# A change to a kernel

A Trainium2 kernel in raw Bass. Each change is traced through the code before it is run; then its result is given, and at the end why.

## The inputs

The reference program's inputs, by name, type and shape:

~~~text
L0_attn_x: float32 [8, 512, 128]
L0_attn_w_qkv: float32 [128, 3072]
L0_attn_w_o: float32 [1024, 128]
L0_attn_log_p: float32 [16, 1, 1]
L0_attn_log_a: float32 [16, 1, 1]
L0_attn_w1: float32 [32, 32]
L0_attn_b1: float32 [32]
L0_attn_w2: float32 [32, 16]
L0_attn_b2: float32 [16]
L0_ffn_Wm: float32 [128, 128]
L0_ffn_bm: float32 [128]
L0_ffn_expert_emb: float32 [16, 16]
L0_ffn_W1: float32 [16, 16, 64]
L0_ffn_b1: float32 [16, 64]
L0_ffn_W2: float32 [16, 64, 16]
L0_ffn_b2: float32 [16, 16]
L0_ffn_Wo: float32 [128, 128]
L0_ffn_bo: float32 [128]
~~~

## The kernel

This version passes the check below. Parts that the changes do not touch are left out, as marked.

~~~python
from contextlib import ExitStack
import numpy as np
import concourse.bass as bass
from concourse import mybir
F32 = mybir.dt.float32
F32R = mybir.dt.float32r
ALU = mybir.AluOpType
ACT = mybir.ActivationFunctionType
AX = mybir.AxisListType.X
P = 128
B, L, D = 8, 512, 128
ROWS = B * L
BLOCKS = ROWS // P
H, HD = 16, 64
C = 2 * H
PAIRS = H // 2
QB = L // P
# ... lines 18 to 24 stand in the diff
CH = 512
CHUNKS = ROWS // CH
EPS = 1e-5
MASKED = -1e30
def shape_constants():
    f = np.float32
    inv_freq = (f(1.0) / np.power(f(10000.0), np.arange(0, HD, 2, dtype=f) / f(HD))).astype(f)
    freqs = np.outer(np.arange(L, dtype=f), inv_freq).astype(f)
    emb = np.concatenate([freqs, freqs], -1)
    cos, sin = np.cos(emb).astype(f).T, np.sin(emb).astype(f).T
    sign = np.where(np.arange(HD) < HD // 2, f(-1), f(1))[:, None]
    cols = np.arange(L) - (L - TQ)
    dist = (np.arange(P) // H)[:, None] - cols[None]
# ... lines 38 to 40 left out
    for s in range(S):
        for half in range(2):
            want = s * E + half * (E // 2) + k // SD
            sel[want, s, half, k] = 1
    return {
        "c_ident": np.eye(P, dtype=f),
        "c_cos": np.concatenate([cos, cos]),
        "c_sin": np.concatenate([sin * sign, sin * sign]),
# ... lines 49 to 53 left out
def norm_and_gates(nc, x, Wm, bm, emb, c, xnT_dram, gT_dram):
    with ExitStack() as ctx:
        def sb(name, shape, dt=F32):
            return ctx.enter_context(nc.sbuf_tensor(name, shape, dt))
        def ps(name, shape):
            return ctx.enter_context(nc.psum_tensor(name, shape, F32))
        def sem(name):
            return ctx.enter_context(nc.semaphore(name))
        G = BLOCKS * S
        x_all = sb("x_all", [P, BLOCKS, D])
        ident = sb("n_ident", [P, P])
# ... lines 65 to 71 left out
        xT = sb("n_xT", [P, CH])
        hT = sb("n_hT", [P, CH])
        logit = sb("logit", [P, G, E])
        ex = sb("ex", [P, G, E])
        t1 = sb("t1", [P, G, E])
        first = sb("first", [P, G, E])
        red = sb("red", [P, 6, G])
        gT = sb("n_gT", [P, CH])
        pT = ps("n_pT", [P, CH])
# ... lines 81 to 85 left out
        x_loaded = sem("x_loaded")
# ... lines 87 to 104 left out
        bc = lambda a: a.unsqueeze(2).broadcast_to([P, G, E])
        block = ctx.enter_context(nc.Block())
        @block.sync
        def _(sp):
            sp.sem_inc(xT_stored, 16)
            sp.sem_inc(gT_stored, 16)
            sp.dma_start(x_all[:], x.rearrange("(k p) n -> p k n", p=P)).then_inc(x_loaded, 16)
            sp.dma_start(ident[:], c["c_ident"]).then_inc(consts, 16)
# ... lines 113 to 118 left out
            with sp.Fori(0, CHUNKS) as i:
                sp.wait_ge(xT_ready, i + 2)
                sp.dma_start(xnT_dram[i], xT[:]).then_inc(xT_stored, 16)
# ... lines 122 to 130 left out
        def _(dve):
# ... lines 132 to 136 left out
            dve.sem_inc(lg_ready, 1)
            dve.wait_ge(x_loaded, 16)
# ... lines 139 to 142 left out
            link(nc.vector.tensor_tensor(mean, stats[:, :, 1], stats[:, :, 4], ALU.add))
            link(nc.vector.tensor_tensor(dm, stats[:, :, 1], stats[:, :, 4], ALU.subtract))
            link(nc.vector.tensor_tensor(dm, dm, dm, ALU.mult))
            link(nc.vector.tensor_tensor(var, stats[:, :, 2], stats[:, :, 5], ALU.add))
            link(nc.vector.tensor_scalar(var, var, 1.0 / D, EPS, ALU.mult, ALU.add))
            nc.vector.scalar_tensor_tensor(out=var, in0=dm, scalar=0.25, in1=var, op0=ALU.mult,
                                           op1=ALU.add).then_inc(var_ready, 1)
            dve.wait_ge(std_ready, 1)
            link(nc.vector.reciprocal(rstd, rstd))
            link(nc.vector.scalar_tensor_tensor(out=nmr, in0=mean, scalar=-0.5, in1=rstd, op0=ALU.mult,
                                                op1=ALU.mult))
            with dve.Fori(0, CHUNKS) as i:
                dve.wait_ge(xT_psum, i + 1)
                for j in range(4):
                    last = nc.vector.tensor_scalar(xn[:, j, :], x_all[:, i * 4 + j, :],
                                                   small[:, 3, bass.ds(i * 4 + j, 1)],
                                                   small[:, 4, bass.ds(i * 4 + j, 1)], ALU.mult, ALU.add)
                last.then_inc(xn_ready, 1)
# ... lines 161 to 164 left out
            rmax, ridx, rmax2, ridx2, rsum, rinv = (red[:, j, :] for j in range(6))
            erev_b = erev[:].unsqueeze(1).broadcast_to([P, G, E])
# ... lines 167 to 169 left out
            link(nc.vector.scalar_tensor_tensor(out=t1[:], in0=logit[:], scalar=0.0, in1=erev_b,
                                                op0=ALU.is_equal, op1=ALU.mult))
            link(nc.vector.tensor_reduce(ridx, t1[:], AX, ALU.max))
            link(nc.vector.tensor_tensor(first[:], t1[:], bc(ridx), ALU.is_equal))
            dve.wait_ge(ex_ready, 1)
            link(nc.vector.scalar_tensor_tensor(out=logit[:], in0=first[:], scalar=MASKED, in1=logit[:],
                                                op0=ALU.mult, op1=ALU.add))
            link(nc.vector.tensor_reduce(rmax2, logit[:], AX, ALU.max))
            link(nc.vector.tensor_tensor(t1[:], logit[:], bc(rmax2), ALU.is_equal))
# ... lines 179 to 185 left out
            nc.vector.tensor_tensor(ex[:], ex[:], bc(rinv), ALU.mult).then_inc(gates_ready, 1)
        @block.scalar
        def _(act):
            act.sem_inc(xT_ready, 1)
            act.sem_inc(hT_ready, 1)
# ... lines 191 to 193 left out
            with act.Fori(0, CHUNKS) as i:
                act.wait_ge(xT_stored, i * 16 + 16)
                act.wait_ge(xT_psum, i + 2)
                nc.scalar.activation(xT[:], pT[:], ACT.Copy).then_inc(xT_ready, 1)
                act.wait_ge(lg_psum, i + 1)
                act.wait_ge(hT_psum, i + 1)
                nc.scalar.activation(hT[:], pH[:], ACT.Identity, bias=bmc[:]).then_inc(hT_ready, 1)
            act.wait_ge(diff_ready, 1)
            nc.scalar.activation(ex[:], logit[:], ACT.Exp).then_inc(ex_ready, 1)
# ... lines 203 to 207 left out
        def _(pe):
            pe.sem_inc(xT_psum, 1)
            pe.sem_inc(lg_psum, 1)
            pe.wait_ge(consts, 16 * N_CONST)
            with pe.Fori(0, CHUNKS) as i:
                pe.wait_ge(xT_ready, i + 1)
                pe.wait_ge(xn_ready, i + 1)
                for j in range(4):
                    last = nc.tensor.transpose(pT[:, j * P:(j + 1) * P], xn[:, j, :], ident[:])
                last.then_inc(xT_psum, 1)
                pe.wait_ge(hT_ready, i + 1)
                pe.wait_ge(xT_ready, i + 2)
                nc.tensor.matmul(pH[:], wm[:], xT[:], start=True, stop=True).then_inc(hT_psum, 1)
                pe.wait_ge(lg_ready, i + 1)
                pe.wait_ge(hT_ready, i + 2)
                for j in range(4):
                    last = nc.tensor.matmul(pL[:, j * P:(j + 1) * P], hT[:, j * P:(j + 1) * P], emb_bd[:],
                                            start=True, stop=True)
                last.then_inc(lg_psum, 1)
            pe.wait_ge(gates_ready, 1)
            for i in range(CHUNKS):
                if i:
                    pe.wait_ge(gT_ready, i)
                for j in range(4):
                    k = 4 * i + j
                    last = nc.tensor.transpose(pG[:, j * P:(j + 1) * P],
                                               ex[:, k * S:(k + 1) * S, :].rearrange("p g e -> p (g e)"), ident[:])
                last.then_inc(gT_psum, 1)
def experts(nc, x, Wm, bm, W1, b1, W2, b2, Wo, bo, c, xnT_dram, gT_dram, xf_dram):
    with ExitStack() as ctx:
        def sb(name, shape, dt=F32):
            return ctx.enter_context(nc.sbuf_tensor(name, shape, dt))
        def ps(name, shape):
            return ctx.enter_context(nc.psum_tensor(name, shape, F32))
        def sem(name):
            return ctx.enter_context(nc.semaphore(name))
# ... lines 244 to 248 left out
        HB, AB = 2, 4
        ident = sb("e_ident", [P, P])
# ... lines 251 to 261 left out
        xT = sb("e_xT", [P, CH])
# ... lines 263 to 268 left out
        hid = sb("e_hid", [P, AB, CH])
# ... lines 270 to 291 left out
        up_done = sem("up_done")
        gelu_done = sem("e_gelu_done")
        down_done = sem("down_done")
# ... lines 295 to 311 left out
        def _(sp):
            sp.sem_inc(xf_stored, 16)
            sp.dma_start(xT[:], xnT_dram[0]).then_inc(xT_loaded, 16)
            sp.dma_start(gT[:], gT_dram[0]).then_inc(gT_loaded, 16)
            sp.dma_start(ident[:], c["c_ident"]).then_inc(consts, 16)
# ... lines 317 to 339 left out
            def chunk(n, par, last):
                if not last:
                    sp.wait_ge(t_psum, 4 * n + 4)
                    sp.dma_start(xT[:], xnT_dram[n + 1]).then_inc(xT_loaded, 16)
# ... lines 344 to 359 left out
        def _(act):
            act.sem_inc(gelu_done, HB)
            act.wait_ge(consts, 16 * N_CONST)
            def slots(n, k):
                act.wait_ge(tr_ready, 4 * n + k + 1)
                act.wait_ge(t_psum, 4 * n + k + 1)
                nc.scalar.activation(tt[:], p_m[:], ACT.Identity, bias=bm_rep[:, k:k + 1]).then_inc(t_ready, 1)
            for k in range(SP):
                slots(0, k)
            def chunk(n, par, last):
                for u in range(UNITS):
                    for q in range(EU):
                        j = EU * u + q
                        k = 64 * n + j
                        act.wait_ge(up_done, k + 1)
                        act.wait_ge(down_done, k + 1)
                        ep = (u % 2) * EU + q
                        nc.scalar.activation(hid[:, j % AB, :], p_hid[:, j % HB, :], ACT.Gelu,
                                             bias=b1c[:, ep:ep + 1]).then_inc(gelu_done, 1)
                    if not last and u % 2 == 0 and 2 <= u <= 8:
# ... lines 380 to 382 left out
        def _(dve):
            dve.sem_inc(tr_ready, 1)
            dve.sem_inc(g_ready, 2)
            dve.sem_inc(z_ready, 2)
            dve.sem_inc(yT_ready, 1)
            dve.sem_inc(xf_ready, 1)
# ... lines 389 to 391 left out
            for part in (1, 3):
                r = slice(part * Q, (part + 1) * Q)
                w = w1r[r].rearrange("p s e i -> p s (e i)")
                nc.vector.tensor_tensor(w, w1f[r], w.bitcast(F32), ALU.subtract).then_inc(weights, 1)
            def split_slots(n, par, k):
                if not isinstance(n, int) or n:
                    dve.wait_ge(up_done, 64 * n - 63)
# ... lines 399 to 414 left out
            def chunk(n, par, last):
                for u in range(UNITS):
# ... lines 417 to 420 left out
                    dve.wait_ge(down_done, 4 * g + 4 + AB)
                    dve.wait_ge(g_ready, g + 1 + 2)
                    nc.vector.scalar_tensor_tensor(out=z[:, u % 2, :], in0=p_eo[:, u % 2, :],
                                                   scalar=b2c[:, u % 2:u % 2 + 1], in1=gs[:, u % 2, :],
                                                   op0=ALU.add, op1=ALU.mult).then_inc(z_ready, 1)
                    if not last and u % 2 == 0 and 2 <= u <= 8:
                        split_slots(n + 1, 1 - par, u // 2 - 1)
                    if not last and u == 10:
# ... lines 429 to 431 left out
                nc.vector.tensor_scalar(yT[:], p_y[:], boc[:], None, ALU.add).then_inc(yT_ready, 1)
# ... lines 433 to 435 left out
                nc.vector.tensor_tensor(xf[:], p_m[:].rearrange("p (k n) -> p k n", n=D), xr[:], ALU.add)\
# ... lines 437 to 439 left out
        def _(pe):
            pe.sem_inc(down_done, AB)
            pe.sem_inc(wo_done, 2)
            pe.sem_inc(y_psum, 1)
            pe.wait_ge(consts, 16 * N_CONST)
            pe.wait_ge(weights, 3)
            def slots(n, k):
# ... lines 447 to 451 left out
                nc.tensor.matmul(p_m[:], wm_rep[:, k].rearrange("p a q -> p (a q)"), xT[:],
# ... lines 453 to 455 left out
            def chunk(n, par, last):
                pe.wait_ge(g_split, n + 1)
                pe.wait_ge(tr_ready, 4 * n + 4 + 1)
                def down(j):
                    u, q = divmod(j, EU)
                    if q == 0:
                        pe.wait_ge(z_ready, 16 * n + u + 1)
                    pe.wait_ge(gelu_done, 64 * n + j + 1 + HB)
                    nc.tensor.matmul(p_eo[q * 2 * SD:(q + 1) * 2 * SD, u % 2, :], w2p[:, (u % 2) * EU + q, :],
                                     hid[:, j % AB, :], start=True, stop=True).then_inc(down_done, 1)
# ... lines 466 to 471 left out
                for u in range(UNITS):
                    s = u // 2
                    for q in range(EU):
                        j = EU * u + q
                        pe.wait_ge(gelu_done, 64 * n + j + 1)
                        nc.tensor.matmul(p_hid[:, j % HB, :], w1r[:, s % 2, (u % 2) * EU + q, :],
                                         tr[:, par, s // 2, :], start=True, stop=True).then_inc(up_done, 1)
                        if j >= 2:
                            down(j - 2)
# ... lines 481 to 487 left out
                    if not last and u % 2 == 0 and 2 <= u <= 8:
                        slots(n + 1, u // 2 - 1)
                down(EU * UNITS - 2)
                down(EU * UNITS - 1)
                project(UNITS - 1)
                if not last:
                    pe.wait_ge(t_ready, 4 * n + 8)
                pe.wait_ge(yT_ready, n + 2)
                for k in range(CH // P):
                    last_t = nc.tensor.transpose(p_m[:, k * P:(k + 1) * P], yT[:, k * P:(k + 1) * P], ident[:])
                last_t.then_inc(y_psum, 1)
            over_chunks(pe, chunk)
def attention(nc, w_qkv, w_o, log_p, log_a, w1, b1, w2, b2, c, xnT_dram, xf_dram, out):
    with ExitStack() as ctx:
        def sb(name, shape, dt=F32):
            return ctx.enter_context(nc.sbuf_tensor(name, shape, dt))
        def ps(name, shape):
            return ctx.enter_context(nc.psum_tensor(name, shape, F32))
        def sem(name):
            return ctx.enter_context(nc.semaphore(name))
        HC = HALF * C
        HH = HALF * H
        ident = sb("a_ident", [P, P])
        wqkv = sb("wqkv", [D, 3 * H * HD])
        wo = sb("wo", [P, PAIRS, D])
        w_up = sb("w_up", [P, 2, HC])
        w_down = sb("w_down", [HC, HH])
        cols = sb("cols", [P, 12])
        cos = sb("cos", [P, L])
# ... lines 517 to 532 stand in the diff
        y = sb("y", [P, D])
        mx = sb("mx", [P, TILES])
# ... lines 535 to 542 stand in the diff
        p_up = ps("p_up", [P, 2, 2, L])
        p_down = ps("p_down", [P, 2, L])
        p_gap = ps("p_gap", [P, 2, L])
        zeroed = sem("a_zeroed")
        consts = sem("a_consts")
        pr_zeroed = sem("pr_zeroed")
        sp_abs = sem("sp_abs")
        sp_exp = sem("sp_exp")
        sp_ln = sem("sp_ln")
        sp_sum = sem("sp_sum")
        ker_ln = sem("ker_ln")
        ker_ready = sem("ker_ready")
        tables = sem("tables")
# ... lines 556 to 569 stand in the diff
        sc_ready = sem("sc_ready")
        logit_turn = sem("logit_turn")
        norm_turn = sem("norm_turn")
        load_turn = sem("load_turn")
        logit_done = sem("logit_done")
        nmx_ready = sem("nmx_ready")
        exp_done = sem("exp_done")
        rsum_ready = sem("rsum_ready")
        norm_done = sem("norm_done")
        gap_fill = sem("gap_fill")
        gap_read = sem("gap_read")
        y_stored = sem("y_stored")
        N_CONST = 7 + 2 * 2 * HALF + HALF + HALF + 3 * TQ
        PROLOGUE = 4 + H + 4
        def plan(last_batch):
            at, base = {}, 0
# ... lines 586 to 593 stand in the diff
        UNITS, PER_BATCH = plan(False)
        UNITS_LAST, _ = plan(True)
        def unit(b, ib, kind, k=0):
            at = (UNITS_LAST if isinstance(b, int) else UNITS)[ib, kind] + k
            return PER_BATCH * b + (PROLOGUE + at), at % 2
        assert PER_BATCH % 2 == 0 and PROLOGUE % 2 == 0
        def over_batches(eng, step):
            with eng.Fori(0, B - 1) as b:
                for ib in range(QB):
                    step(b, ib, False)
            for ib in range(QB):
                step(B - 1, ib, True)
        def ahead(b, ib, m):
# ... lines 607 to 615 stand in the diff
        @block.sync
        def _(sp):
            sp.dma_start(wqkv[:], w_qkv).then_inc(consts, 16)
            sp.dma_start(xT[:, 0, :], xnT_dram[0, :, 0:P]).then_inc(xT_loaded[0], 16)
            sp.dma_start(xT[:, 1, :], xnT_dram[0, :, P:2 * P]).then_inc(xT_loaded[1], 16)
            sp.dma_start(cos[:], c["c_cos"]).then_inc(consts, 16)
            sp.dma_start(sin[:], c["c_sin"]).then_inc(consts, 16)
            sp.dma_start(dist, c["c_dist"]).then_inc(consts, 16)
            sp.dma_start(mask, c["c_mask"]).then_inc(consts, 16)
            sp.dma_start(ident[:], c["c_ident"]).then_inc(consts, 16)
            for i in range(TQ):
                r = slice(i * H, (i + 1) * H)
                sp.dma_start(cols[r, 0:1], log_p).then_inc(consts, 16)
                sp.dma_start(cols[r, 1:2], log_a).then_inc(consts, 16)
                sp.dma_start(cols[r, 2:3], b2.rearrange("(n a) -> n a", a=1)).then_inc(consts, 16)
            sp.wait_ge(zeroed, 1)
            for i in range(HALF):
                sp.dma_start(cols[i * C:(i + 1) * C, 3:4], b1.rearrange("(n a) -> n a", a=1)).then_inc(consts, 16)
                sp.dma_start(w_down[i * C:(i + 1) * C, i * H:(i + 1) * H], w2).then_inc(consts, 16)
                for half in range(2):
                    for kind in range(2):
                        r = HH * (half ^ kind) + i * H
                        sp.dma_start(w_up[r:r + H, half, i * C:(i + 1) * C], w1[kind * H:(kind + 1) * H, :])\
                            .then_inc(consts, 16)
            sp.dma_start(wo[:], w_o.rearrange("(c k) n -> k c n", k=P)).then_inc(consts, 16)
            sp.wait_ge(ker_ready, 1)
            for r in range(RING):
                sp.dma_start(xa[HH:, 0, r, :], ker[:HH, :]).then_inc(ker_placed, 16)
# ... lines 644 to 688 stand in the diff
            sp.wait_ge(y_stored, 16 * BLOCKS + 16)
        @block.gpsimd
        def _(pool):
# ... lines 692 to 715 stand in the diff
        @block.scalar
        def _(act):
            act.sem_inc(gelu_done, 2)
            act.wait_ge(consts, 16 * N_CONST)
            act.wait_ge(sp_abs, 1)
            nc.scalar.activation(cols[:, 6:8], cols[:, 4:6], ACT.Exp, scale=-1.0).then_inc(sp_exp, 1)
            act.wait_ge(sp_exp, 1)
            nc.scalar.activation(cols[:, 8:10], cols[:, 6:8], ACT.Ln, bias=1.0).then_inc(sp_ln, 1)
# ... lines 724 to 745 stand in the diff
                                           op0=ALU.mult, op1=ALU.max).then_inc(sp_abs, 1)
            dve.wait_ge(sp_ln, 1)
            nc.vector.scalar_tensor_tensor(out=cols[:, 10:12], in0=cols[:, 0:2], scalar=0.0, in1=cols[:, 8:10],
                                           op0=ALU.max, op1=ALU.add).then_inc(sp_sum, 1)
            dve.wait_ge(ker_ln, 1)
            nc.vector.tensor_scalar(ker, ker, cols[:, 10:11], -1.0, ALU.mult, ALU.mult).then_inc(ker_ready, 1)
            dve.wait_ge(ker_ready, 1)
            nc.vector.scalar_tensor_tensor(out=ker_mask[:], in0=ker, scalar=cols[:, 2:3], in1=mask,
                                           op0=ALU.add, op1=ALU.add).then_inc(tables, 1)
            dve.wait_ge(pr_zeroed, 1)
            def scores_read(at, ib, after=lambda h: None):
                w = slice(0, (ib + 1) * P)
                for h in range(H):
                    k, bank = at(h)
                    dve.wait_ge(gap_fill, k + 1)
                    nc.vector.tensor_scalar(std[:, h, w], p_gap[:, bank, w], HD ** -0.5, None, ALU.mult)\
                        .then_inc(gap_read, 1)
                    after(h)
            def qk_read(at, m):
                for j in range(4):
                    k, bank = at(j)
# ... lines 767 to 782 stand in the diff
            dve.wait_ge(ker_placed, 16 * 2 * RING)
            dve.wait_ge(tables, 1)
# ... lines 785 to 806 stand in the diff
                def normalise(j):
# ... lines 808 to 846 stand in the diff
                dve.wait_ge(gap_fill, k + 1)
                nc.vector.tensor_tensor(y[:], p_gap[:, bank, 0:D], xf[:], ALU.add).then_inc(gap_read, 1)
            over_batches(dve, step)
# ... lines 850 to 856 stand in the diff
                if j == 0:
                    pe.wait_ge(xT_loaded[ib], 16 * b + 16)
                pe.wait_ge(gap_read, k + 1)
                for i in range(4):
                    m = 4 * j + i
                    last_mm = nc.tensor.matmul(p_gap[:, bank, i * P:(i + 1) * P], wqkv[:, m * P:(m + 1) * P],
                                               xT[:, ib, :], start=True, stop=True)
                last_mm.then_inc(gap_fill, 1)
            def scores_unit(at, h, b, ib):
                k, bank = at(h)
                if h == 0:
                    pe.wait_ge(ropeq, 4 * b + ib + 1)
                    pe.wait_ge(ropek, 4 * b + ib + 1)
                r = slice(HD * (h % 2), HD * (h % 2) + HD)
# ... lines 871 to 877 stand in the diff
                scores_unit(lambda j: (4 + j, j % 2), h, 0, 0)
            for j in range(4):
# ... lines 880 to 946 stand in the diff
                    last_mm = nc.tensor.matmul(p_gap[:, bank, 0:D], oT[:, i, :], wo[:, i, :],
                                               start=(i == 0), stop=(i == PAIRS - 1))
                last_mm.then_inc(gap_fill, 1)
            over_batches(pe, step)
def build(nc, a, c, out):
    xnT_dram = nc.dram_tensor("xnT_scratch", [CHUNKS, D, CH], F32, kind="Internal").ap()
    gT_dram = nc.dram_tensor("gT_scratch", [CHUNKS, P, CH], F32, kind="Internal").ap()
    xf_dram = nc.dram_tensor("xf_scratch", [ROWS, D], F32, kind="Internal").ap()
# ... lines 955 to 965 left out
def kernel(**inputs):
# ... lines 967 to 972 left out
    for name in _INS:
        a = _np.ascontiguousarray(inputs[name])
        arrays[f"in_{name}"] = a
        args[name] = nc.dram_tensor(f"in_{name}", a.shape, _mybir.dt.from_np(a.dtype), kind="ExternalInput").ap()
    for name, a in shape_constants().items():
        a = _np.ascontiguousarray(a)
        arrays[name] = a
        consts[name] = nc.dram_tensor(name, a.shape, _mybir.dt.from_np(a.dtype), kind="ExternalInput").ap()
    out = nc.dram_tensor("out_0", (B, L, D), _mybir.dt.float32, kind="ExternalOutput").ap()
# ... lines 982 to 984 left out
~~~

## The check

Each version is built for the chip and then run in the instruction-level simulator with its race detector on. The run must end, and the outputs must be finite and agree with the reference within bounds. A version can fail by a data race, a semaphore race, a deadlock, NaN or inf, wrong values, a read of memory that it has not written, or a refusal by the build. The simulator fills memory that was never written with NaN and refuses most reads of bytes that still belong to an earlier tile. The race detector takes semaphore waits and drains, with what follows from them, as order. Queue order serves between TensorE's matmuls and transposes, except in the row-tile case below; on another engine it does not order a compute instruction's write after an earlier compute instruction's read, whatever the distance. It also counts as data races, when nothing orders them, two engines on one PSUM bank and 32-partition quadrant, reads included; two matmuls from different row tiles of one tiling mode into one bank and quadrant; and two Pool instructions in which different Q7 cores both read or both write the same 16 partitions, the cores being counted from each operand's start partition. A wait on an engine's compute instruction covers its earlier compute instructions. Most reads of SBUF or PSUM bytes last written under another tensor's name are refused, padding included.

## Change 1, to the kernel above

~~~diff
--- before.py
+++ after.py
@@ -18,7 +18,12 @@
 TQ = 8
 TILES = P // TQ
 HALF = TQ // 2
-RING = 4
+GT = 8
+RING = 8
+GROUPS = TILES // GT
+GQ = GT * TQ
+LAG = 2
+HIDS = LAG + 1
 S, SD = 8, 16
 E, I = 16, 64
 EP = E // 2
@@ -517,16 +522,15 @@
         sin = sb("sin", [P, L])
         ker_mask = sb("ker_mask", [P, L])
         xa = sb("xa", [P, 2, RING, L])
-        sc = sb("sc", [P, RING, L])
         std = sb("std", [P, H, L])
-        hid = sb("hid", [P, 2, 2, L])
+        hid = sb("hid", [P, HIDS, 2, L])
         pr = sb("pr", [P, TILES, L])
-        pT = sb("pT", [P, QB, H, P])
+        pT = sb("pT", [P, QB, H, GQ])
         vv = sb("vv", [P, QB, H * HD])
         kk = sb("kk", [P, PAIRS, L])
+        raw = sb("raw", [P, 2, PAIRS, P])
+        rot = sb("rot", [P, 2, PAIRS, P])
         q = sb("q", [P, PAIRS, P])
-        qrot = sb("qrot", [P, PAIRS, P])
-        kraw = sb("kraw", [P, PAIRS, P])
         xT = sb("a_xT", [P, QB, P])
         oT = sb("oT", [P, PAIRS, P])
         xf = sb("a_xf", [P, D])
@@ -535,8 +539,6 @@
         nmx = sb("nmx", [P, TILES])
         sums = sb("sums", [P, TILES])
         rsum = sb("rsum", [P, TILES])
-        krot = sb("krot", [P, PAIRS, P])
-        q_tiled = oT
         dist = std[:, 0, :]
         mask = std[:, 1, :]
         ker = std[:, 2, :]
@@ -556,14 +558,12 @@
         ker_placed = sem("ker_placed")
         xT_loaded = [sem(f"xT_loaded{i}") for i in range(QB)]
         xf_loaded = sem("a_xf_loaded")
-        rotq_loaded = sem("rotq_loaded")
-        rotk_loaded = sem("rotk_loaded")
+        rot_loaded = sem("rot_loaded")
         ropeq = sem("ropeq")
         ropek = sem("ropek")
         qstep = sem("qstep")
         kstep = sem("kstep")
-        x_loaded = [sem(f"x_loaded{i}") for i in range(RING)]
-        sc_loaded = [sem(f"sc_loaded{i}") for i in range(RING)]
+        x_loaded = [sem(f"a_x_loaded{i}") for i in range(RING)]
         up_done = sem("a_up_done")
         gelu_done = sem("a_gelu_done")
         down_done = sem("a_down_done")
@@ -586,8 +586,8 @@
             for ib in range(QB):
                 more = last_batch and ib == QB - 1
                 more2 = last_batch and ib >= QB - 2
-                for kind, count in (("scores", 0 if more else H), ("v", 2), ("qk", 0 if more2 else 4),
-                                    ("t", (ib + 1) * QB), ("pv", 2), ("o", 1)):
+                for kind, count in (("v", 2), ("qk", 0 if more2 else 4), ("t0", 2 * (ib + 1)), ("pv0", 1),
+                                    ("scores", 0 if more else H), ("t1", 2 * (ib + 1)), ("pv1", 1), ("o", 1)):
                     at[ib, kind] = base
                     base += count
             return at, base
@@ -607,9 +607,14 @@
             return (b, ib + m) if ib + m < QB else (b + 1, ib + m - QB)
         def window(t):
             return slice(L - TQ * (t + 1), L)
+        def keys(ib, t):
+            return slice(L - (ib + 1) * P, L - P + TQ * (t + 1))
         def tiled(a, apart):
-            v = a[:].rearrange("p c (a n) -> p (c a) n", n=4 * TQ)
+            v = a.rearrange("p c (a n) -> p (c a) n", n=4 * TQ)
             return v.rearrange("p a (i b) -> p a b i", b=4) if apart else v.rearrange("p a (b i) -> p a b i", b=4)
+        def fillers(ib, r):
+            n = 2 * (ib + 1)
+            return [u for u in range(n) if 1 + u * (GT - 2) // n == r]
         def wide(table):
             return table.unsqueeze(1).broadcast_to([P, PAIRS, P])
         block = ctx.enter_context(nc.Block())
@@ -644,45 +649,43 @@
                 sp.dma_start(xa[:HH, 1, r, :], ker[HH:, :]).then_inc(ker_placed, 16)
             sp.wait_ge(ker_placed, 16 * 2 * RING)
             def rotate():
-                for raw, rot, loaded in ((q, qrot, rotq_loaded), (kraw, krot, rotk_loaded)):
-                    for h in range(4):
-                        to, fr = h * 32, (h ^ 1) * 32
-                        sp.dma_start(rot[to:to + 32], raw[fr:fr + 32]).then_inc(loaded, 16)
-            def tile(b, ib, t):
+                for h in range(4):
+                    to, fr = h * 32, (h ^ 1) * 32
+                    sp.dma_start(rot[to:to + 32], raw[fr:fr + 32]).then_inc(rot_loaded, 16)
+            def load(b, ib, t):
                 g = 64 * b + (16 * ib + t)
-                r, w = t % RING, window(16 * ib + t)
                 n_keys = TQ * (16 * ib + t + 1)
                 row = 32 * (t // 4) + t % 4
                 sp.wait_ge(up_done, g + 1)
+                sp.wait_ge(sc_ready, g + 1)
                 for half in range(2):
                     fr = row + 16 * half
-                    sp.dma_start(xa[HH * half:HH * half + HH, half, r, w], std[fr:fr + 13:4, :, 0:n_keys])\
-                        .then_inc(x_loaded[r], 16)
-                sp.wait_ge(logit_done, g + 1)
-                sp.dma_start(sc[:, r, w], std[row:row + 29:4, :, 0:n_keys]).then_inc(sc_loaded[r], 16)
+                    sp.dma_start(xa[HH * half:HH * half + HH, half, t % RING, window(16 * ib + t)],
+                                 std[fr:fr + 13:4, :, 0:n_keys]).then_inc(x_loaded[t % RING], 16)
             sp.sem_inc(y_stored, 16)
             sp.wait_ge(gap_read, 4 + 2)
             rotate()
             sp.wait_ge(gap_read, 4 + H + 2)
             for t in range(RING):
-                tile(0, 0, t)
+                load(0, 0, t)
             sp.wait_ge(gap_read, PROLOGUE + 2)
             out_rows = out.rearrange("(b k p) n -> b k p n", k=QB, p=P)
             xf_rows = xf_dram.rearrange("(b k p) n -> b k p n", k=QB, p=P)
             def step(b, ib, last):
-                if not (last and ib == QB - 1):
+                more = not (last and ib == QB - 1)
+                if more:
                     rotate()
                 if not (last and ib >= QB - 2):
                     bn, ibn = ahead(b, ib, 2)
                     sp.dma_start(xT[:, ibn, :], xnT_dram[bn, :, ibn * P:(ibn + 1) * P]).then_inc(xT_loaded[ibn], 16)
                 sp.dma_start(xf[:], xf_rows[b, ib]).then_inc(xf_loaded, 16)
                 for t in range(RING, TILES):
-                    tile(b, ib, t)
-                if not (last and ib == QB - 1):
+                    load(b, ib, t)
+                if more:
                     sp.wait_ge(gap_read, unit(b, ib, "scores", H)[0] + 2)
                     sp.sem_inc(load_turn, 1)
                     for t in range(RING):
-                        tile(*ahead(b, ib, 1), t)
+                        load(*ahead(b, ib, 1), t)
                 sp.wait_ge(gap_read, unit(b, ib, "o")[0] + 1 + 2)
                 sp.dma_start(out_rows[b, ib], y[:]).then_inc(y_stored, 16)
             over_batches(sp, step)
@@ -692,24 +695,27 @@
             nc.gpsimd.memset(w_up[:], 0.0)
             nc.gpsimd.memset(w_down[:], 0.0).then_inc(zeroed, 1)
             nc.gpsimd.memset(pr[:], 0.0).then_inc(pr_zeroed, 1)
+            pool.sem_inc(sc_ready, RING)
+            pool.wait_ge(pr_zeroed, 1)
             pool.wait_ge(tables, 1)
-            steps = [0]
             def rope_keys(b, ib):
                 m = 4 * b + ib
                 cs = slice(ib * P, (ib + 1) * P)
-                pool.wait_ge(rotk_loaded, 64 * m + 64)
-                nc.gpsimd.tensor_tensor(kraw[:], kraw[:], wide(cos[:, cs]), ALU.mult).then_inc(kstep, 1)
-                nc.gpsimd.tensor_tensor(krot[:], krot[:], wide(sin[:, cs]), ALU.mult).then_inc(kstep, 1)
+                pool.wait_ge(rot_loaded, 64 * m + 64)
+                nc.gpsimd.tensor_tensor(raw[:, 1], raw[:, 1], wide(cos[:, cs]), ALU.mult).then_inc(kstep, 1)
+                nc.gpsimd.tensor_tensor(rot[:, 1], rot[:, 1], wide(sin[:, cs]), ALU.mult).then_inc(kstep, 1)
                 pool.wait_ge(kstep, 2 * m + 2)
-                nc.gpsimd.tensor_tensor(kk[:, :, cs], kraw[:], krot[:], ALU.add).then_inc(ropek, 1)
+                nc.gpsimd.tensor_tensor(kk[:, :, cs], raw[:, 1], rot[:, 1], ALU.add).then_inc(ropek, 1)
             rope_keys(0, 0)
             def step(b, ib, last):
                 for t in range(TILES):
-                    g = 64 * b + (16 * ib + t)
-                    w = window(16 * ib + t)
-                    pool.wait_ge(sc_loaded[t % RING], 16 * (16 * b + (4 * ib + t // RING)) + 16)
-                    nc.gpsimd.tensor_tensor(sc[:, t % RING, w], sc[:, t % RING, w], ker_mask[:, w], ALU.add)\
-                        .then_inc(sc_ready, 1)
+                    w, wx = keys(ib, t), window(16 * ib + t)
+                    pool.wait_ge(x_loaded[t % RING], 32 * (8 * b + (2 * ib + t // RING)) + 32)
+                    for half in range(2):
+                        r = slice(HH * half, HH * half + HH)
+                        last_add = nc.gpsimd.tensor_tensor(pr[r, t, w], xa[r, half, t % RING, wx], ker_mask[r, wx],
+                                                           ALU.add)
+                    last_add.then_inc(sc_ready, 1)
                     if t == 5 and not (last and ib == QB - 1):
                         rope_keys(*ahead(b, ib, 1))
             over_batches(pool, step)
@@ -724,22 +730,22 @@
             act.wait_ge(sp_sum, 1)
             nc.scalar.activation(ker, dist, ACT.Ln, bias=1.0, scale=cols[:, 11:12]).then_inc(ker_ln, 1)
             def step(b, ib, last):
-                for t in range(TILES):
-                    g = 64 * b + (16 * ib + t)
-                    n_keys = TQ * (16 * ib + t + 1)
-                    act.wait_ge(down_done, g + 1)
-                    act.wait_ge(up_done, g + 1 + RING)
-                    nc.scalar.activation(hid[:, t % 2, :, 0:n_keys], p_up[:, t % 2, :, 0:n_keys], ACT.Gelu,
-                                         bias=cols[:, 3:4]).then_inc(gelu_done, 1)
-                act.wait_ge(nmx_ready, 4 * b + ib + 1)
-                for t in range(TILES):
-                    w = slice(L - (ib + 1) * P, L - P + TQ * (t + 1))
-                    nc.scalar.activation(pr[:, t, w], pr[:, t, w], ACT.Exp, bias=nmx[:, t:t + 1],
-                                         accum_out=sums[:, t:t + 1]).then_inc(exp_done, 1)
+                for G in range(GROUPS):
+                    for t in range(GT * G, GT * G + GT):
+                        g = 64 * b + (16 * ib + t)
+                        n_keys = TQ * (16 * ib + t + 1)
+                        act.wait_ge(down_done, 64 * b + (16 * ib + (t + 1 if t >= HIDS else HIDS)))
+                        act.wait_ge(up_done, g + 1 + RING)
+                        nc.scalar.activation(hid[:, t % HIDS, :, 0:n_keys], p_up[:, t % 2, :, 0:n_keys], ACT.Gelu,
+                                             bias=cols[:, 3:4]).then_inc(gelu_done, 1)
+                    act.wait_ge(nmx_ready, 8 * b + (2 * ib + G) + 1)
+                    for t in range(GT * G, GT * G + GT):
+                        nc.scalar.activation(pr[:, t, keys(ib, t)], pr[:, t, keys(ib, t)], ACT.Exp,
+                                             bias=nmx[:, t:t + 1], accum_out=sums[:, t:t + 1]).then_inc(exp_done, 1)
             over_batches(act, step)
         @block.vector
         def _(dve):
-            dve.sem_inc(logit_done, RING)
+            dve.sem_inc(logit_done, 2)
             dve.sem_inc(gap_read, 2)
             dve.wait_ge(consts, 16 * N_CONST)
             nc.vector.scalar_tensor_tensor(out=cols[:, 4:6], in0=cols[:, 0:2], scalar=-1.0, in1=cols[:, 0:2],
@@ -767,16 +773,16 @@
                     if j == 2 and (not isinstance(m, int) or m):
                         dve.wait_ge(ropek, m)
                     dve.wait_ge(gap_fill, k + 1)
-                    nc.vector.tensor_copy((q, kraw)[j // 2][:, (j % 2) * 4:(j % 2) * 4 + 4, :],
+                    nc.vector.tensor_copy(raw[:, j // 2, (j % 2) * 4:(j % 2) * 4 + 4, :],
                                           p_gap[:, bank, :].rearrange("p (c n) -> p c n", n=P)).then_inc(gap_read, 1)
             def rope_queries(b, ib):
                 m = 4 * b + ib
                 cs = slice(ib * P, (ib + 1) * P)
-                dve.wait_ge(rotq_loaded, 64 * m + 64)
-                nc.vector.tensor_tensor(q[:], q[:], wide(cos[:, cs]), ALU.mult).then_inc(qstep, 1)
-                nc.vector.tensor_tensor(qrot[:], qrot[:], wide(sin[:, cs]), ALU.mult).then_inc(qstep, 1)
+                dve.wait_ge(rot_loaded, 64 * m + 64)
+                nc.vector.tensor_tensor(raw[:, 0], raw[:, 0], wide(cos[:, cs]), ALU.mult).then_inc(qstep, 1)
+                nc.vector.tensor_tensor(rot[:, 0], rot[:, 0], wide(sin[:, cs]), ALU.mult).then_inc(qstep, 1)
                 dve.wait_ge(qstep, 2 * m + 2)
-                nc.vector.tensor_tensor(tiled(q_tiled, True), tiled(q, False), tiled(qrot, False), ALU.add)\
+                nc.vector.tensor_tensor(tiled(q[:], True), tiled(raw[:, 0], False), tiled(rot[:, 0], False), ALU.add)\
                     .then_inc(ropeq, 1)
             qk_read(lambda j: (j, j % 2), 0)
             rope_queries(0, 0)
@@ -785,22 +791,22 @@
             scores_read(lambda j: (4 + j, j % 2), 0)
             qk_read(lambda j: (4 + H + j, j % 2), 1)
             def step(b, ib, last):
-                n = 4 * b + ib
-                for t in range(TILES):
+                more = not (last and ib == QB - 1)
+                def logits(t):
                     g = 64 * b + (16 * ib + t)
                     n_keys = TQ * (16 * ib + t + 1)
-                    dve.wait_ge(down_done, g + 1 + 2)
-                    dve.wait_ge(sc_ready, g + 1)
+                    w = keys(ib, t)
+                    dve.wait_ge(down_done, g + 1 + HIDS)
+                    dve.wait_ge(sc_ready, g + 1 + RING)
                     dve.sem_inc(logit_turn, 1)
-                    w = slice(L - (ib + 1) * P, L - P + TQ * (t + 1))
                     nc.vector.tensor_tensor_reduce(
-                        out=pr[:, t, w], in0=p_down[:, t % 2, 0:n_keys], in1=sc[:, t % RING, window(16 * ib + t)],
+                        out=pr[:, t, w], in0=p_down[:, t % 2, 0:n_keys], in1=pr[:, t, w],
                         scale=1.0, scalar=-3e38, op0=ALU.add, op1=ALU.max, accum_out=mx[:, t:t + 1])\
                         .then_inc(logit_done, 1)
-                    if t == 5 and not (last and ib == QB - 1):
-                        rope_queries(*ahead(b, ib, 1))
-                dve.wait_ge(logit_done, 64 * b + (16 * ib + 16) + RING)
-                nc.vector.tensor_scalar(nmx[:], mx[:], -1.0, None, ALU.mult).then_inc(nmx_ready, 1)
+                def negate_maxima(G):
+                    r = slice(GT * G, GT * G + GT)
+                    dve.wait_ge(logit_done, 64 * b + (16 * ib + GT * G + GT) + 2)
+                    nc.vector.tensor_scalar(nmx[:, r], mx[:, r], -1.0, None, ALU.mult).then_inc(nmx_ready, 1)
                 def inverse_sums(j):
                     dve.wait_ge(exp_done, 64 * b + (16 * ib + 4 * j + 4))
                     nc.vector.reciprocal(rsum[:, 4 * j:4 * j + 4], sums[:, 4 * j:4 * j + 4]).then_inc(rsum_ready, 1)
@@ -808,39 +814,61 @@
                     dve.wait_ge(rsum_ready, 16 * b + (4 * ib + j) + 1)
                     dve.sem_inc(norm_turn, 1)
                     for t in range(4 * j, 4 * j + 4):
-                        w = slice(L - (ib + 1) * P, L - P + TQ * (t + 1))
-                        nc.vector.tensor_scalar(pr[:, t, w], pr[:, t, w], rsum[:, t:t + 1], None, ALU.mult)\
-                            .then_inc(norm_done, 1)
-                at_h = {4: 0, 7: 1, 10: 2, 13: 3}
-                def softmax_ends(h):
-                    if h in at_h:
-                        inverse_sums(at_h[h])
-                    if h - 1 in at_h:
-                        normalise(at_h[h - 1])
-                if not (last and ib == QB - 1):
-                    scores_read(lambda j: unit(b, ib, "scores", j), (ib + 1) % QB,
-                                softmax_ends)
-                else:
-                    for j in range(4):
-                        inverse_sums(j)
-                        normalise(j)
+                        nc.vector.tensor_scalar(pr[:, t, keys(ib, t)], pr[:, t, keys(ib, t)], rsum[:, t:t + 1], None,
+                                                ALU.mult).then_inc(norm_done, 1)
+                def transposed(G, u):
+                    four, kb = divmod(u, ib + 1)
+                    k, bank = unit(b, ib, f"t{G}", u)
+                    dve.wait_ge(gap_fill, k + 1)
+                    nc.vector.tensor_copy(pT[:, kb, :, 4 * TQ * four:4 * TQ * (four + 1)],
+                                          p_gap[:, bank, :].rearrange("p (i h) -> p h i", h=H)).then_inc(gap_read, 1)
+                def values(G):
+                    k, bank = unit(b, ib, f"pv{G}")
+                    dve.wait_ge(gap_fill, k + 1)
+                    nc.vector.tensor_copy(oT[:, :, GQ * G:GQ * G + GQ],
+                                          p_gap[:, bank, :].rearrange("p (c n) -> p c n", n=GQ)).then_inc(gap_read, 1)
+                for t in range(GT):
+                    logits(t)
+                    if t == 5 and more:
+                        rope_queries(*ahead(b, ib, 1))
+                negate_maxima(0)
                 for j in range(2):
                     k, bank = unit(b, ib, "v", j)
                     dve.wait_ge(gap_fill, k + 1)
                     nc.vector.tensor_copy(vv[:, ib, j * L:(j + 1) * L], p_gap[:, bank, :]).then_inc(gap_read, 1)
                 if not (last and ib >= QB - 2):
-                    qk_read(lambda j: unit(b, ib, "qk", j), n + 2)
-                for j in range((ib + 1) * QB):
-                    four, kb = divmod(j, ib + 1)
-                    k, bank = unit(b, ib, "t", j)
-                    dve.wait_ge(gap_fill, k + 1)
-                    nc.vector.tensor_copy(pT[:, kb, :, 4 * TQ * four:4 * TQ * (four + 1)],
-                                          p_gap[:, bank, :].rearrange("p (i h) -> p h i", h=H)).then_inc(gap_read, 1)
+                    qk_read(lambda j: unit(b, ib, "qk", j), 4 * b + (ib + 2))
                 for j in range(2):
-                    k, bank = unit(b, ib, "pv", j)
-                    dve.wait_ge(gap_fill, k + 1)
-                    nc.vector.tensor_copy(oT[:, 4 * j:4 * j + 4, :],
-                                          p_gap[:, bank, :].rearrange("p (c n) -> p c n", n=P)).then_inc(gap_read, 1)
+                    inverse_sums(j)
+                for j in range(2):
+                    normalise(j)
+                for r in range(GT):
+                    if r >= LAG:
+                        logits(GT + r - LAG)
+                    for u in fillers(ib, r):
+                        transposed(0, u)
+                values(0)
+                logits(TILES - 2)
+                if more:
+                    def between(h):
+                        if h == 1:
+                            logits(TILES - 1)
+                            negate_maxima(1)
+                        if h in (7, 11):
+                            inverse_sums(2 + (h == 11))
+                        if h in (8, 12):
+                            normalise(2 + (h == 12))
+                    scores_read(lambda j: unit(b, ib, "scores", j), (ib + 1) % QB, between)
+                else:
+                    logits(TILES - 1)
+                    negate_maxima(1)
+                    for j in range(2, 4):
+                        inverse_sums(j)
+                        normalise(j)
+                for u in range(2 * (ib + 1)):
+                    transposed(1, u)
+                values(1)
+                n = 4 * b + ib
                 k, bank = unit(b, ib, "o")
                 dve.wait_ge(y_stored, 16 * n + 16)
                 dve.wait_ge(xf_loaded, 16 * n + 16)
@@ -850,7 +878,7 @@
         @block.tensor
         def _(pe):
             pe.sem_inc(up_done, RING)
-            pe.sem_inc(down_done, 2)
+            pe.sem_inc(down_done, HIDS)
             pe.wait_ge(consts, 16 * N_CONST)
             def qk_unit(at, j, b, ib):
                 k, bank = at(j)
@@ -871,7 +899,7 @@
                 n_keys = (ib + 1) * P
                 pe.wait_ge(gap_read, k + 1)
                 nc.tensor.matmul(p_gap[:, bank, 0:n_keys],
-                                 q_tiled[r, h // 2, :], kk[r, h // 2, 0:n_keys], start=True, stop=True).then_inc(gap_fill, 1)
+                                 q[r, h // 2, :], kk[r, h // 2, 0:n_keys], start=True, stop=True).then_inc(gap_fill, 1)
             for j in range(4):
                 qk_unit(lambda j: (j, j % 2), j, 0, 0)
             for h in range(H):
@@ -880,67 +908,82 @@
                 qk_unit(lambda j: (4 + H + j, j % 2), j, 0, 1)
             pe.wait_ge(ker_placed, 16 * 2 * RING)
             def step(b, ib, last):
+                more = not (last and ib == QB - 1)
                 def up(t):
                     g = 64 * b + (16 * ib + t)
-                    r = t % RING
                     n_keys = TQ * (16 * ib + t + 1)
+                    pe.wait_ge(x_loaded[t % RING], 32 * (8 * b + (2 * ib + t // RING)) + 32)
                     pe.wait_ge(gelu_done, g + 1)
-                    pe.wait_ge(x_loaded[r], 32 * (16 * b + (4 * ib + t // RING)) + 32)
                     for half in range(2):
                         last_mm = nc.tensor.matmul(p_up[:, t % 2, half, 0:n_keys], w_up[:, half, :],
-                                                   xa[:, half, r, window(16 * ib + t)], start=True, stop=True)
+                                                   xa[:, half, t % RING, window(16 * ib + t)], start=True, stop=True)
                     last_mm.then_inc(up_done, 1)
                 def down(t):
                     g = 64 * b + (16 * ib + t)
                     n_keys = TQ * (16 * ib + t + 1)
-                    pe.wait_ge(logit_done, g + 1 + 2)
+                    pe.wait_ge(logit_done, g + 1)
                     pe.wait_ge(gelu_done, g + 1 + 2)
                     for half in range(2):
                         last_mm = nc.tensor.matmul(p_down[HH * half:HH * half + HH, t % 2, 0:n_keys], w_down[:],
-                                                   hid[:, t % 2, half, 0:n_keys], start=True, stop=True)
+                                                   hid[:, t % HIDS, half, 0:n_keys], start=True, stop=True)
                     last_mm.then_inc(down_done, 1)
-                for t in range(TILES):
+                def v_unit(j):
+                    k, bank = unit(b, ib, "v", j)
+                    pe.wait_ge(gap_read, k + 1)
+                    v0 = 2 * H * HD + j * L
+                    nc.tensor.matmul(p_gap[:, bank, :], xT[:, ib, :], wqkv[:, v0:v0 + L], start=True, stop=True)\
+                        .then_inc(gap_fill, 1)
+                def transpose(G, u):
+                    four, kb = divmod(u, ib + 1)
+                    k, bank = unit(b, ib, f"t{G}", u)
+                    if kb == 0:
+                        pe.wait_ge(norm_done, 64 * b + (16 * ib + GT * G + 4 * four + 4))
+                    pe.wait_ge(gap_read, k + 1)
+                    c0 = L - (ib + 1 - kb) * P
+                    for i in range(4):
+                        last_mm = nc.tensor.transpose(p_gap[:, bank, i * P:(i + 1) * P],
+                                                      pr[:, GT * G + 4 * four + i, c0:c0 + P], ident[:])
+                    last_mm.then_inc(gap_fill, 1)
+                def values(G):
+                    k, bank = unit(b, ib, f"pv{G}")
+                    pe.wait_ge(gap_read, k + 2)
+                    for i in range(PAIRS):
+                        for kb in range(ib + 1):
+                            for r in range(2):
+                                h = 2 * i + r
+                                last_mm = nc.tensor.matmul(
+                                    p_gap[HD * r:HD * r + HD, bank, i * GQ:(i + 1) * GQ],
+                                    vv[:, kb, h * HD:(h + 1) * HD], pT[:, kb, h, :],
+                                    start=(kb == 0), stop=(kb == ib))
+                    last_mm.then_inc(gap_fill, 1)
+                for t in range(GT):
                     up(t)
-                    if t:
-                        down(t - 1)
-                more = not (last and ib == QB - 1)
+                    if t >= LAG:
+                        down(t - LAG)
+                down(GT - 2)
+                down(GT - 1)
+                for j in range(2):
+                    v_unit(j)
+                if not (last and ib >= QB - 2):
+                    for j in range(4):
+                        qk_unit(lambda j: unit(b, ib, "qk", j), j, *ahead(b, ib, 2))
+                for r in range(GT):
+                    up(GT + r)
+                    if r >= LAG:
+                        down(GT + r - LAG)
+                    for u in fillers(ib, r):
+                        transpose(0, u)
+                values(0)
+                down(TILES - 2)
                 for h in range(H if more else 0):
                     scores_unit(lambda j: unit(b, ib, "scores", j), h, *ahead(b, ib, 1))
                     if h == 1:
                         down(TILES - 1)
                 if not more:
                     down(TILES - 1)
-                for j in range(2):
-                    k, bank = unit(b, ib, "v", j)
-                    pe.wait_ge(gap_read, k + 1)
-                    v0 = 2 * H * HD + j * L
-                    nc.tensor.matmul(p_gap[:, bank, :], xT[:, ib, :], wqkv[:, v0:v0 + L], start=True, stop=True)\
-                        .then_inc(gap_fill, 1)
-                if not (last and ib >= QB - 2):
-                    for j in range(4):
-                        qk_unit(lambda j: unit(b, ib, "qk", j), j, *ahead(b, ib, 2))
-                for j in range((ib + 1) * QB):
-                    four, kb = divmod(j, ib + 1)
-                    k, bank = unit(b, ib, "t", j)
-                    pe.wait_ge(norm_done, 64 * b + (16 * ib + 4 * four + 4))
-                    pe.wait_ge(gap_read, k + 1)
-                    c0 = L - (ib + 1 - kb) * P
-                    for i in range(4):
-                        last_mm = nc.tensor.transpose(p_gap[:, bank, i * P:(i + 1) * P],
-                                                      pr[:, 4 * four + i, c0:c0 + P], ident[:])
-                    last_mm.then_inc(gap_fill, 1)
-                pe.wait_ge(gap_read, unit(b, ib, "pv")[0] + 2)
-                for j in range(2):
-                    k, bank = unit(b, ib, "pv", j)
-                    for i in range(4):
-                        for kb in range(ib + 1):
-                            for r in range(2):
-                                h = 2 * (4 * j + i) + r
-                                last_mm = nc.tensor.matmul(
-                                    p_gap[HD * r:HD * r + HD, bank, i * P:(i + 1) * P],
-                                    vv[:, kb, h * HD:(h + 1) * HD], pT[:, kb, h, :],
-                                    start=(kb == 0), stop=(kb == ib))
-                    last_mm.then_inc(gap_fill, 1)
+                for u in range(2 * (ib + 1)):
+                    transpose(1, u)
+                values(1)
                 k, bank = unit(b, ib, "o")
                 pe.wait_ge(gap_read, k + 2)
                 for i in range(PAIRS):
~~~

### Trace

**1. Hunks in order.**
- Constants: RING 4→8; GT=8, GROUPS=2, GQ=64, LAG=2, HIDS=3.
- Buffers: `sc`, `qrot`, `kraw`, `krot` and the alias `q_tiled` go; `hid` gets 3 slots; `pT` becomes [P,4,16,64]; `raw`, `rot` [P,2,8,128] are new.
- Semaphores: one `rot_loaded`; `sc_loaded` goes.
- `plan`: order v, qk, t0, pv0, scores, t1, pv1, o.
- Helpers `keys`, `tiled`, `fillers`.
- SP: `rotate` makes 4 DMAs; `load` waits on `up_done` and `sc_ready`; the `logit_done` wait goes.
- Pool: `sc_ready` primed by 8; adds `xa` and `ker_mask` into `pr` by halves.
- ACT: Gelu and Exp per group of 8.
- DVE: `logit_done` primed by 2; rope on `raw`/`rot` into `q`; logits in place on `pr`; step reordered.
- PE: `down_done` primed by 3; step reordered.

**2. SBUF per partition, KiB.** `xa` 16→32, `sc` −8, `hid` 8→12, `pT` 32→16. The rope buffers go from 16 (q, qrot, kraw, krot) to 20 (raw 8, rot 8, q 4). The net change is 0, so space does not grow.

**3. Unit counts.** One step has 2+4+2(ib+1)+1+16+2(ib+1)+1+1 = 25+4(ib+1) units: 29, 33, 37, 41. The sum is 140, which is even, so the assert holds. Banks follow `at % 2` and alternate from prologue unit 23 (bank 1) to unit 24 (bank 0). `fillers` for n=2 gives r=1,4. For n=8 it gives 1,1,2,3,4,4,5,6, which is every u in order, on both engines.

**4. `x_loaded` counts.** Each slot is loaded twice a step, 32 each time, so 8 loads a batch. `32*(8b+2ib+t//8)+32` gives 32 for g=0, 64 for g=8, 96 for g=16. These agree with the loads.

**5. Is the `xa` slot reused safely?** `load(g)` waits `up_done ≥ g+1` and `sc_ready ≥ g+1`, both primed by 8. For g=8, the value 9 means up(0) and the Pool add of tile 0 are done. Both readers of slot 0 are covered.

**6. Pool operands.** All are in SBUF. `pr[r]`, `xa[r]`, `ker_mask[r]` each start at partition 0 or each at 64. Widths for ib=0, t=0: `keys` = 384:392, `window` = 504:512, both 8. For ib=3, t=15: 0:512 and 0:512. `xa[64*half:, half]` is the part that `load` writes.

**7. The two Pool adds as neighbours.** The loop `for half in range(2)` issues half 0 on partitions 0:64 and half 1 on 64:128, with no wait between. The Trainium skill, GPSIMD Engine Reference, states that consecutive Pool instructions are no barrier between cores. Under the check's rule cores count from each operand's start. Tile t half 0: cores 0–3 touch partitions 0–63. Half 1: cores 0–3 touch 64–127. The partitions are disjoint, so this pair closes. Across tiles the same half has the same mapping, including the reads of `ker_mask[r, wx]`. The rope instructions map core k to 16k.., but touch `raw`, `rot`, `cos`, `sin`, `kk` only. The `memset(pr)` has a different mapping on 64–127 and is covered by `pool.wait_ge(pr_zeroed, 1)`. If the rule compared partitions without regard to tensor, rope reads and half-1 reads would clash; the wording leaves that open.

**8. Is the Pool write of `pr[:, t]` ordered after the previous step's PE transposes of it?** Its only wait is `x_loaded`. Take step n+1.
- t<8: SP issues these loads after `gap_read ≥ unit("scores", H)+2`, so DVE has read all scores units of step n. Those follow t0 units in `plan`, and each DVE read waited on `gap_fill`. Transposes of tiles 0–7 are complete. Exp and normalise precede them through `norm_done`. Closed.
- t≥8: SP issues `load(b, ib, 8..15)` in step n+1, after `sp.wait_ge(gap_read, unit(b, ib, "o")[0] + 1 + 2)` of step n, which follows the t1 reads. Closed.

**9. `std` overwritten by scores while loads read it?** DVE writes `std[:, 0]` in step n after `gap_fill` of scores unit 0. PE issues that after `up(15)`, which waited `x_loaded[7]`, and after the earlier ups for the other slots. A wait on the scores matmul covers earlier PE instructions. With `sc` gone no other DMA reads `std`.

**10. `hid` and `down_done`.** Gelu t≥3 waits 16n+t+1, so down(t−3) is done, the last reader of slot t%3. For t<3 it waits 16n+3, which means all downs of the previous step; tile 15 uses slot 0, as does the next tile 0. `p_up`: `up` waits `gelu_done ≥ g+1` with priming 2, so Gelu(g−2) has freed the bank. `p_down`: `logit_done ≥ g+1` with priming 2 means logits(g−2). `logits` waits g+4 (down(g)) and g+9 (Pool add g). All match.

**11. Deadlock in the second group?** Gelu(8) follows Exp of group 0, which needs `negate_maxima(0)`, logits(7), down(7); PE issues that before the v units. At r=1 transpose(0,0) needs `norm_done` 4, which DVE gives before its r loop. up(10) needs Gelu(8), which needs up(8) and down(5). down(10) at r=4 needs logits(8), DVE r=2. down(14) needs logits(12), r=6. down(15) follows scores h=1 and needs logits(13), r=7. DVE's `logits(15)` after reading h=1 needs down(15) and Gelu(15), which needs down(12). Loads 8–15 need up and Pool adds of 0–7. No cycle forms. `rsum_ready` and `exp_done` counts keep j=0..3 in order.

**12. `raw`, `rot`, `q`.** `rotate()` in step n follows the "o" wait of step n−1, hence that step's `qk_read`; in step 0 it follows `gap_read ≥ 26`. It overwrites `rot` after the previous rope: DVE read scores units whose h=0 waited on `ropeq` and `ropek`. `qk_read(n+2)` writes `raw[:,0]` after `rope_queries(n+1)` on DVE. The earlier add read `raw[:,0]`. DVE waits `gap_fill` for the qk unit, and nothing on PE has yet waited `ropeq` for n+1: the scores now come after qk. Between them DVE has `negate_maxima(0)`, which waits `logit_done` for logits(7), a later DVE instruction than the add at t=5. A wait on an engine's compute instruction covers its earlier compute instructions, so this closes. For `raw[:,1]`, j=2 waits `ropek ≥ m` = n+2, the rope of n+1. The rotate DMA read of `raw` is covered by DVE's `rot_loaded` wait. In the prologue the second `qk_read` follows scores reads that depend on `ropeq ≥ 1`. `q` is rewritten at t=5 after DVE saw step n−1's scores fills.

**13. `rot_loaded`.** Waits are for the full 64m+64. The next rotate comes only after both ropes have finished, so no mixed increments meet a wait.

**14. `pT`, `oT`, `mx`, `nmx`.** `transposed(1,0)` rewrites `pT` after DVE waited on the pv0 fill. `values` waits k+2, so all t units are read. Output [128, 64] per pair fills 512 columns; each group's kb run interleaves r=0,1 in different quadrants. `oT[:, :, 64G:]` has shape 8×64. `kk[:, :, cs]` is written at Pool t=5, after the scores reads of the previous step; `vv[:, ib]` after the previous pv. `mx` rewrites follow `exp_done`, which follows `nmx_ready`. `nmx` rewrites follow the previous `exp_done` waits.

**15. Values.** The old `sc` load took rows `row:row+29:4`, 8 queries × 16 heads. The halves take `row..row+12` and `row+16..row+28`, the same rows onto the same partitions, so `pr` = scores + `ker_mask` + `p_down` as before. Tile t holds columns of `pT` at 8(t−8G), matching `oT` column 8t. The first `xa` fill `xa[HH:, 0, r]` runs over all 8 slots with `16*2*RING`.

**16. Forecast.** No certain fault is found. The riskiest new access is the Pool write into `pr[r, t, w]`, closed by the `x_loaded` wait behind SP's two `gap_read` waits. The half-partition Pool adds under the core rule are the remaining doubt. The version is expected to pass.

Verdict before the run: it passes the check (chance of passing: 70 in 100).

### Result

The version failed with a data race.

~~~text
RaceCondition: Serialization hazard (Pool instruction with Q7 core 0 reading SBUF partitions 64-79 then Pool instruction with Q7 core 4 reading SBUF partitions 64-79): the earlier instruction is Pool instruction #27 and engine Pool is only synchronized with Pool instructions through #15 when the current instruction issues; two Q7 cores both reading, or both writing, the same 16 SBUF partitions at the same time can corrupt data and hang the Pool engine (seen on trn2 hardware). Make the Pool engine wait for the earlier instruction's completion before it issues the current one.
Earlier instruction:
I-5220 :  PL TensorTensor out=[dt.float32@pr_set+527232:[[8192, 64], [1, 48]]] in=[dt.float32@xa_set+531408:[[8192, 64], [1, 48]], dt.float32@ker_mask_set+33232:[[512, 64], [1, 48]]] op=AluOpType.add  update:S[sc_ready]++1
Current instruction:
I-5230 :  PL TensorTensor wait:S[rot_loaded]>=R[Pool_tmp_5227] out=[dt.float32@raw_set+1024:[[2048, 128], [1, 1024]]] in=[dt.float32@raw_set+1024:[[2048, 128], [1, 1024]], dt.float32@cos_set+128:[[512, 128], [0, 8], [1, 128]]] op=AluOpType.mult  update:S[kstep]++1
~~~

## Trying a fix

Step 7 left this clash open: at `t == 5`, I-5220 (half 1) reads partitions 64-79 with core 0, rope's I-5230 with core 4; Pool is synchronized through #15, not #27. Repair needs completion waits before rope and, for the mirrored slip, between rope and the next half-1 add.

~~~diff
--- before.py
+++ after.py
@@ -707,4 +707,5 @@
                 pool.wait_ge(kstep, 2 * m + 2)
                 nc.gpsimd.tensor_tensor(kk[:, :, cs], raw[:, 1], rot[:, 1], ALU.add).then_inc(ropek, 1)
+                pool.wait_ge(ropek, m + 1)
             rope_keys(0, 0)
             def step(b, ib, last):
@@ -718,4 +719,5 @@
                     last_add.then_inc(sc_ready, 1)
                     if t == 5 and not (last and ib == QB - 1):
+                        pool.wait_ge(sc_ready, 64 * b + (16 * ib + t + 1) + RING)
                         rope_keys(*ahead(b, ib, 1))
             over_batches(pool, step)
~~~

Priming by 8 plus six adds gives 14 on `sc_ready` at the first rope inside a step, exactly the value awaited, and `ropek` reaches m + 1 when rope m ends. Both counts come from Pool instructions already issued, so neither wait can close a cycle, and no space is added. Half-0 adds share rope's core mapping. The remaining risk is a second fault in the reordered step that this early stop hid; the other counts agree. Chance of passing: 86 in 100.

The patched version passed the check.

The run bears out the two waits taken together; the patched version was not run on a chip. The patch cures the fault. It gives up overlap on Pool: tile 6's half-0 add, which shares the rope's mapping, now also waits for `ropek`. The wait after `rope_keys(0, 0)` adds no needed order, since tile 0's loads already follow scores that waited on `ropek`. No run tested either edit alone.

## Why change 1 failed

The deciding rule is in the check: two unordered Pool instructions race when different Q7 cores, counted from each operand's start partition, both read or both write the same 16 partitions. No tensor is named. `rot_loaded` does not follow the add, so it gave no order. In the old kernel the add on `sc[:, t % RING, w]` spanned 128 partitions, with the rope's mapping.

The message reports corruption and hangs seen on trn2.

The trace in hindsight. Step 7 reached the pair and released it. It dismissed the rope because those instructions "touch `raw`, `rot`, `cos`, `sin`, `kk` only", then wrote: "If the rule compared partitions without regard to tensor, rope reads and half-1 reads would clash; the wording leaves that open." The check's wording is "different Q7 cores both read or both write the same 16 partitions", with no tensor condition, so the clash followed as written.

Before the patch, the printed Pool step had only `pool.wait_ge(rot_loaded, 64 * m + 64)` between the half-1 add of t=5 and the rope, and those DMAs do not depend on the add. The mirror pair, the rope's `kk` add before tile 6's half-1 add, was unordered too, though no message reported it; the patched version orders both. Step 16 should have ranked this as a certain race rather than "the remaining doubt". Step 9 also says that "no other DMA reads `std`". The `ker_placed` DMAs read it through `ker = std[:, 2, :]`, but `dve.wait_ge(ker_placed, 16 * 2 * RING)` orders them before the first scores write, so this slip hid no race. The counts in steps 2 to 4 recount correctly.

To carry over. When a change alters the start partition of a Pool operand, compare its core-to-partition mapping with that of every Pool instruction not ordered against it, whatever tensors they touch. Where different cores would both read or both write the same 16 partitions, look for a completion wait between the two instructions. The two half adds need none between them, since their partitions are disjoint.
